# A change to a kernel

A Trainium2 kernel in raw Bass. Each change is traced through the code before it is run; then its result is given, and at the end why.

## The inputs

From the reference program:

~~~python
kernel_name = 'mk_gnn_preln_d2_gnn_r8_1206c7'
~~~

The reference program's inputs, by name, type and shape:

~~~text
x: float32 [12500, 256]
src: int32 [200000]
dst: int32 [200000]
edge_attr_16: float32 [200000, 16]
edge_attr_4: float32 [200000, 4]
L0_gnn_W_up0: float32 [64, 64]
L0_gnn_W_up1: float32 [64, 64]
L0_gnn_M1: float32 [16, 64]
L0_gnn_M2: float32 [64, 64]
L0_gnn_M3: float32 [64, 64]
L0_gnn_M4: float32 [64, 256]
L0_gnn_W_lin0: float32 [64, 64]
L0_gnn_W_lin1: float32 [64, 64]
L0_gnn_Wsc0: float32 [64, 64]
L0_gnn_Wsc1: float32 [64, 64]
L0_gnn_Wc0: float32 [64, 5]
L0_gnn_Wc1: float32 [64, 4]
L0_gnn_WB0: float32 [64, 64]
L0_gnn_WB1: float32 [64, 64]
L0_gnn_gamma0: float32 [64]
L0_gnn_beta0: float32 [64]
L0_gnn_gamma1: float32 [64]
L1_gnn_W1: float32 [256, 256]
L1_gnn_al1: float32 [4, 64]
L1_gnn_ar1: float32 [4, 64]
L1_gnn_b1: float32 [256]
L1_gnn_W2: float32 [256, 256]
L1_gnn_al2: float32 [4, 64]
L1_gnn_ar2: float32 [4, 64]
L1_gnn_b2: float32 [256]
~~~

## The kernel

This version passes the check below. Parts that the changes do not touch are left out, as marked.

~~~python
from contextlib import ExitStack
import numpy as np
import concourse.bass as bass
from concourse import mybir
F32, I32, BF16 = mybir.dt.float32, mybir.dt.int32, mybir.dt.bfloat16
ALU, ACT = mybir.AluOpType, mybir.ActivationFunctionType
X = mybir.AxisListType.X
P = 128
N, E, C, H, HID, R = 12500, 200000, 64, 4, 64, 16
D = 4 * C
NT = -(-N // P)
NP_ = NT * P
NPAIR = NT // 2
NQUAD = -(-NT // 4)
VALID = N - (NT - 1) * P
HALF = 4 * P
SBT = 32
SB = -(-E // (SBT * P))
T = SB * SBT
EP = T * P
# ... lines 21 to 33 stand in the diff
    def at(self, i, k=None, back=0):
        k = (self.per if k is None else k) - back * self.per
        return i * (self.per * self.inc) + (self.base + k * self.inc)
class Count:
    def __init__(self, sem):
        self.sem, self.n = sem, 0
# ... lines 40 to 43 left out
def bc(ap, dim, shape):
    return ap.unsqueeze(dim).to_broadcast(shape)
def col(ap, n):
    return bass.IndirectOffsetOnAxis(ap=ap[:, n:n + 1], axis=0)
# ... lines 48 to 53 left out
def program(nc, a, out):
    q = Shared()
    q.a, q.out, q.sems = a, out, []
    top = ExitStack()
    with top:
# ... lines 59 to 62 left out
        def sb(ctx, name, shape, dt=F32):
            return ctx.enter_context(nc.sbuf_tensor(unique(name), shape, dt))
# ... lines 65 to 71 left out
        q.sb, q.pb, q.sem = sb, pb, sem
        q.table0 = dram("table0", (NP_, D))
        q.table1 = dram("table1", (NP_, FR))
        q.hT_d = dram("hT_d", (P, 2, NP_))
        q.oT_d = dram("oT_d", (NQUAD, P, 4, 2 * P))
        q.x1_d = dram("x1_d", (NP_, D))
        q.er_d = dram("er_d", (NP_, H))
        q.sums0_x = dram("sums0", (4 * P + EP + 1, D))
# ... lines 80 to 86 stand in the diff
        q.ident = sb(top, "ident", [P, P])
        q.upper = sb(top, "upper", [P, P])
        q.lastpos = sb(top, "lastpos", [P, T])
        q.whole = sb(top, "whole", [P, T])
        q.seg_add, q.seg_back, q.seg_mul = (sb(top, "seg_" + n, [P, SB * H * (SBT + 1)], BF16) for n in ("add", "back", "mul"))
        q.samep = sb(top, "samep", [P, CH])
        q.chunk_node, q.chunk_at, q.chunk_head, q.chunk_fix = (sb(top, "chunk_" + n, [P, 1], I32) for n in ("node", "at", "head", "fix"))
        q.chunk_link = sb(top, "chunk_link", [P, H])
        q.chunk_whole = sb(top, "chunk_whole", [H, P])
        q.head_idx = sb(top, "head_idx", [TP, TG], I32)
        q.fix_idx = sb(top, "fix_idx", [TP, TG], I32)
        q.node_id = sb(top, "node_id", [P, P], I32)
        q.cut_idx = sb(top, "cut_idx", [P, P], I32)
        q.cut_f = sb(top, "cut_f", [P, P])
# ... lines 101 to 107 stand in the diff
        layer0_nodes(nc, q)
        node_edges(nc, q)
        layer0_edges(nc, q)
# ... lines 111 to 120 left out
def structure(nc, q):
    a, sb, pb = q.a, q.sb, q.pb
    line = a["dst_line"]
    with ExitStack() as c:
# ... lines 125 to 140 left out
        own = Count(q.sem("st_pool"))
        made = {}
        lay = [(src, dst, g0) for src, dst in ((lp, q.lastpos), (same, q.whole)) for g0 in range(0, TG, 4)]
        flat = lambda x: x[:, :, :].rearrange("p g e -> p (g e)")[:, ::-1]
        with nc.Block() as block:
            @block.gpsimd
            def _(eng):
                eng.iota(ii[:, :], pattern=[[1, P]], base=0, channel_multiplier=0).then_inc(s_io, 1)
                n = own.up(eng.memset(q.ident[:, :], 0.0))
                eng.wait_ge(own.sem, n)
                eng.affine_select(out=q.ident[:, :], in_=q.ident[:, :], compare_op=ALU.not_equal, fill=1.0, base=0,
                                  pattern=[[-1, P]], channel_multiplier=1).then_inc(s_id, 1)
                n = own.up(eng.memset(q.upper[:, :], 1.0))
                eng.wait_ge(own.sem, n)
# ... lines 155 to 161 stand in the diff
            def _(eng):
                eng.memset(q.eps_c[:, :], EPS)
                eng.memset(q.unit[:, 0:H], 1.0)
                eng.memset(q.unit[:, H:], 0.0)
# ... lines 166 to 171 left out
                n = dv.up(eng.tensor_tensor(same[:, :, :], d[:, :, :], dn[:, :, :], ALU.is_equal))
                eng.tensor_tensor(wh[:, :].unsqueeze(2), dp[:, :, 0:1], d[:, :, P - 1:P], ALU.is_equal)
                eng.tensor_tensor(link[:, :].unsqueeze(2), dp[:, :, 0:1], d[:, :, 0:1], ALU.is_equal)
                ends = d[:, :, P - 1:P]
                eng.tensor_scalar(hi_i[:, :].unsqueeze(2), ends, 7, None, ALU.logical_shift_right)
                k = dv.up(eng.tensor_scalar(lo_i[:, :].unsqueeze(2), ends, 127, None, ALU.bitwise_and))
# ... lines 178 to 222 left out
            def _(eng):
# ... lines 224 to 227 left out
                for x in range(2):
                    eng.dma_start(q.er_start.rearrange("(p x e) h -> x p (e h)", p=P, x=2)[x, :, :], z[:, :]).then_inc(s_z, 16)
                eng.dma_start(q.sums0_x[4 * P + EP:, :], z[0:1, 0:D]).then_inc(s_z, 16)
                eng.wait_ge(s_z, 48)
            @block.tensor
            def _(eng):
# ... lines 234 to 243 left out
                for x, (src, dst, g0) in enumerate(lay):
                    eng.wait_ge(dv.sem, max(made["lp"] if src is lp else made["whole"], made["lay"][x - 2] if x > 1 else 0))
                    for g in range(g0, min(g0 + 4, TG)):
                        ins = eng.transpose(ps[x % 2][:, g % 4, 0:TP], src[:, g, :], q.ident[:TP, :TP])
                    ins.then_inc(s_lp, 1)
def layer0_nodes(nc, q):
    a, sb, pb = q.a, q.sb, q.pb
    line = a["dst_line"]
    B, XB, W = 3, 5, SBT + 1
    with ExitStack() as c:
        wup = sb(c, "wup", [P, 2, P])
        x = [sb(c, f"x{b}", [P, 2, D]) for b in range(XB)]
        z = [sb(c, f"z{b}", [P, 2, D]) for b in range(2)]
        st, mv, rs = (sb(c, n, [P, 2, 2, w]) for n, w in (("st", 6), ("mv", 2), ("rs", 1)))
        ends = [sb(c, f"ends{b}", [P, 2, P], I32) for b in range(2)]
# ... lines 259 to 267 stand in the diff
        s_x = [q.sem(f"n0_x{b}") for b in range(XB)]
        s_tab, s_hts = ([q.sem(f"n0_{n}{b}") for b in range(B)] for n in ("tab", "hts"))
        s_c, s_seg = q.sem("n0_c"), q.sem("n0_seg")
# ... lines 271 to 275 left out
        with nc.Block() as block:
            @block.sync
            def _(eng):
# ... lines 279 to 281 left out
                for j in range(2):
                    for h in range(2):
                        eng.dma_start(wup[h * C:(h + 1) * C, j, h * C:(h + 1) * C],
                                      a[f"L0_gnn_W_up{min(2 * j + h, 1)}"]).then_inc(s_w, 16)
                for i in range(NPAIR + 1):
                    if i < NPAIR:
                        if i + XB < NPAIR:
                            eng.wait_ge(s_z, i + 1)
                            eng.dma_start(x[i % XB][:, :, :], xin[i + XB, :, :, :]).then_inc(s_x[i % XB], 16)
                        eng.wait_ge(s_h, i + 1)
# ... lines 292 to 298 stand in the diff
                for b in range(B):
                    n = (NPAIR - b + B - 1) // B
                    eng.wait_ge(s_hts[b], 16 * n)
# ... lines 302 to 311 left out
            def _(eng):
# ... lines 313 to 324 left out
                along = q.samep[:, :].rearrange("p (s t) -> p s t", t=SBT)
                def segments(x):
                    if x == 0:
                        eng.memset(adds[:, :, :, 0:1], -BIG)
                        eng.memset(backs[:, :, :, 0:1], -BIG)
                        eng.memset(muls[:, :, :, 0:1], 0.0)
# ... lines 331 to 337 stand in the diff
                    elif x <= 2 * H:
                        eng.tensor_scalar(adds[:, :, x - H - 1, 1:], along, BIG, -BIG, ALU.mult, ALU.add)
                    elif x <= 3 * H:
                        eng.tensor_scalar(backs[:, :, x - 2 * H - 1, 1:], along[:, :, ::-1], BIG, -BIG, ALU.mult, ALU.add)
# ... lines 342 to 351 stand in the diff
                        n = dv.up(eng.tensor_tensor(first[:, :], first[:, :], base[:, :], ALU.add))
                        eng.wait_ge(dv.sem, n)
                        eng.tensor_copy(q.chunk_head[:, :], first[:, :])
# ... lines 355 to 359 left out
                for i in range(NPAIR):
# ... lines 361 to 372 left out
                    here = slice(2 * i, 2 * i + 2)
# ... lines 374 to 376 left out
                    eng.tensor_reduce(q.upto[:, here], le[:, :, :], X, ALU.add).then_inc(s_le, 1)
# ... lines 378 to 424 left out
def node_edges(nc, q):
    sb, pb = q.sb, q.pb
    with ExitStack() as c:
        cum, cut, cnt, beg, non = (sb(c, n, [P, P]) for n in ("cum_e", "cut_e", "cnt_e", "beg_e", "non_e"))
        tr = pb(c, "tr", [P, 3, 512])[:, :, 0:P]
        line = lambda o: q.behind_d[o:o + P * P].rearrange("(t e) -> t e", e=P)
        s_cut, s_cutT, s_cum, s_out, s_in, s_made, s_T = (q.sem("ne_" + n) for n in ("cut", "cutT", "cum", "out", "in", "made", "T"))
        dv = Count(q.sem("ne_dv"))
        with nc.Block() as block:
# ... lines 434 to 458 left out
            def _(eng):
# ... lines 460 to 464 left out
                eng.transpose(tr[:H, 2, :], q.chunk_link[:, :], q.ident[:, :]).then_inc(s_T, 1)
            @block.sync
            def _(eng):
                eng.wait_ge(s_cum, 1)
                eng.dma_start(line(1), cum[:, :]).then_inc(s_out, 16)
                eng.dma_start(q.behind_d[0:1], non[0, 0:1]).then_inc(s_out, 16)
                eng.wait_ge(s_out, 32)
                eng.dma_start(beg[:, :], line(0)).then_inc(s_in, 16)
def layer0_edges(nc, q):
    a, sb, pb = q.a, q.sb, q.pb
    B = 4
    K = 2 * B
    with ExitStack() as c:
# ... lines 478 to 480 left out
        at = sb(c, "at", [4 * R, 2, HALF])
        sh = sb(c, "sh", [P, B, 8, 4])
        ix = sb(c, "ix", [P, B, 8], I32)
        gb = sb(c, "gb", [P, B, 8, 4, C])
# ... lines 485 to 501 left out
        s_g = [Signal(q.sem(f"g{g}"), per=8, inc=16) for g in range(B)]
        s_mm = Signal(q.sem("mm"), per=6)
        s_si = Signal(q.sem("si"), per=6)
        s_mm.base = s_si.base = 4
        s_pt = Signal(q.sem("pt"), per=K)
        s_ts = Signal(q.sem("ts"), per=K)
# ... lines 508 to 511 left out
        s_sum = Signal(q.sem("sum"), per=K, ahead=1)
        s_ev = Signal(q.sem("ev"), per=K, ahead=1)
        s_st = [Signal(q.sem(f"st{k}"), per=2, inc=16, ahead=1) for k in range(4)]
        dv = Signal(q.sem("dv"), per=K * 4 + K // 2 * 3, ahead=1)
        out_v = q.sums0_x[0:4 * P + EP, :].rearrange("(b j p) c -> b p j c", j=4, p=P)
# ... lines 517 to 524 left out
        with nc.Block() as block:
            @block.sync
            def _(eng):
                for s in s_st:
                    eng.sem_inc(s.sem, s.base)
                def features(i, m):
                    eng.dma_start(at[:, m, :], a["rbf"][i * 2 + m, :, :]).then_inc(s_at[m].sem, 16)
                def rows(i, g):
# ... lines 533 to 535 left out
                def body(i, last):
                    for k in range(1, K + 1):
                        eng.wait_ge(s_ev.sem, s_ev.at(i, k - 1))
                        eng.nop(nofuse=True)
                        eng.dma_start(out_v[i * K + (k - 1), :, :, :], ost[:, (k - 1) % 4, :, :]).then_inc(s_st[(k - 1) % 4].sem, 16)
                        if k in (4, 8) and not last:
                            eng.wait_ge(s_mm.sem, s_mm.at(i, radial[k]))
                            eng.nop(nofuse=True)
                            features(i + 2, k // 4 - 1)
                        if k % 2 == 1 and not last:
                            eng.wait_ge(s_g[group(k)].sem, s_g[group(k)].at(i))
                            eng.nop(nofuse=True)
                            rows(i + 1, group(k))
                        if k % 2 == 0 and not last:
                            eng.wait_ge(s_msg.sem, s_msg.at(i, k))
                            eng.nop(nofuse=True)
                            harmonics(i + 1, group(k))
# ... lines 553 to 568 left out
                over(eng, body)
                eng.wait_ge(s_ev.sem, s_ev.at(SB - 1, K))
                eng.dma_start(out_v[SB * K, :, :, :], ost[:, K % 4, :, :]).then_inc(s_st[K % 4].sem, 16)
                eng.wait_ge(s_st[0].sem, s_st[0].at(SB - 1) + 16)
                for s in s_st[1:]:
                    eng.wait_ge(s.sem, s.at(SB - 1))
                for m in range(2):
                    eng.wait_ge(s_at[m].sem, 16 * (SB + 1))
            @block.gpsimd
            def _(eng):
                def body(i, last):
                    for g in range(B):
# ... lines 581 to 587 stand in the diff
                over(eng, body)
            @block.tensor
            def _(eng):
                eng.sem_inc(s_sum.sem, s_sum.base - 1)
# ... lines 592 to 605 left out
                def sums(i, k):
# ... lines 607 to 611 left out
                    ins.then_inc(s_sum.sem, 1)
# ... lines 613 to 622 left out
                def body(i, last):
                    for k in range(1, K + 1):
                        if not (last and k == K):
                            eng.wait_ge(s_use.sem, s_use.at(i, k - 1))
                            if k in (4, 8):
                                eng.wait_ge(s_si.sem, s_si.at(i, radial[k] - 1))
                            eng.nop(nofuse=True)
                            paths(k + 1)
                        sums(i, k - 1)
                        if k in radial and not (last and k > 2):
                            eng.wait_ge(s_si.sem, s_si.at(i, radial[k] - 1))
                            if k in (4, 8):
                                m = k // 4 - 1
                                eng.wait_ge(s_at[m].sem, s_at[m].at(i, 1))
                                eng.nop(nofuse=True)
                                first_layer(m)
                            else:
                                eng.nop(nofuse=True)
                                next_layer((k - 1) % 4)
# ... lines 642 to 644 left out
            def _(eng):
                eng.sem_inc(s_ev.sem, s_ev.base - 1)
                eng.sem_inc(s_sel.sem, s_sel.base)
# ... lines 648 to 655 left out
                def choose(i, k):
                    eng.wait_ge(s_sq.sem, s_sq.at(i, k))
                    eng.wait_ge(s_sum.sem, s_sum.at(i, k - 4))
# ... lines 659 to 665 left out
                def evac(i, k):
                    eng.wait_ge(s_sum.sem, s_sum.at(i, k))
                    eng.wait_ge(s_st[k % 4].sem, s_st[k % 4].at(i, k // 4))
# ... lines 669 to 679 left out
                def body(i, last):
                    for k in range(1, K + 1):
                        if not (last and k == K):
                            squares(i, k + 1)
                            if k % 2 == 0:
                                eng.wait_ge(s_sh[group(k + 1)].sem, s_sh[group(k + 1)].at(i + k // K))
                            scaled(i, k + 1)
                            choose(i, k + 1)
                        evac(i, k - 1)
                        if k in radial and not (last and k > 2):
                            eng.wait_ge(s_mm.sem, s_mm.at(i, radial[k]))
                            silu({0: r[0][:, :, :], 1: r[1][:, :, :], 2: r3[:, 1 - pair(k), :, :]}[k % 4])
# ... lines 692 to 694 left out
            def _(eng):
                eng.sem_inc(s_use.sem, s_use.base - 1)
                eng.memset(m1[:, :], 0.0)
                eng.memset(m23[:, :, :], 0.0).then_inc(s_wz, 1)
                eng.sem_inc(dv.sem, dv.base)
# ... lines 700 to 703 left out
                eng.sem_inc(s_msg.sem, s_msg.base - 1)
                eng.wait_ge(s_w, 160)
                eng.tensor_scalar(m4[:, 3 * C:D], m4[:, 3 * C:D], float(np.float32(1.0) / np.sqrt(np.float32(3.0))), None, ALU.mult).then_inc(s_m4, 1)
# ... lines 707 to 710 left out
                def body(i, last):
                    n = 0
                    def own(ins):
                        nonlocal n
                        n += 1
                        ins.then_inc(dv.sem, 1)
                        return n
                    for k in range(1, K + 1):
                        g, b = group(k), k % 4
                        o = 4 * ((k - 1) % 2)
                        ts = slice(o, o + 4)
                        x0 = gb[:, g, ts, 0, :]
                        x1 = gb[:, g, ts, 1:4, :]
                        s1 = bc(sh[:, g, ts, 1:4], 3, [P, 4, 3, C])
# ... lines 725 to 731 stand in the diff
                        total(i, k - 1)
                        eng.wait_ge(s_ts.sem, s_ts.at(i, k))
                        k2 = own(eng.tensor_tensor(w[:, :, 1, :], x0, w[:, :, 1, :], ALU.mult))
                        if k % 2 == 1:
                            eng.wait_ge(dv.sem, dv.at(i, k1))
                            k3 = own(eng.tensor_tensor(qd[:, :, :], dots[:, :, 0, :], dots[:, :, 1, :], ALU.add))
                        eng.wait_ge(s_msg.sem, s_msg.at(i, k - 2))
                        own(eng.tensor_tensor(y[:, :, 1:4, :], x1, bc(w[:, :, 2, :], 2, [P, 4, 3, C]), ALU.mult))
                        if k % 2 == 1:
                            eng.wait_ge(dv.sem, dv.at(i, k3))
                            k6 = own(eng.tensor_tensor(qd[:, :, :], qd[:, :, :], dots[:, :, 2, :], ALU.add))
                        eng.wait_ge(s_sum.sem, s_sum.at(i, k - 4))
                        eng.wait_ge(dv.sem, dv.at(i, k2))
                        own(eng.tensor_tensor(msg[:, b, :, 1:4, :], bc(w[:, :, 1, :], 2, [P, 4, 3, C]), s1, ALU.mult))
                        own(eng.tensor_tensor(y[:, :, 0, :], x0, w[:, :, 0, :], ALU.mult))
                        eng.wait_ge(dv.sem, dv.at(i, k6))
                        eng.tensor_tensor(msg[:, b, :, 0, :], qd[:, ts, :], w[:, :, 3, :], ALU.mult).then_inc(s_use.sem, 1)
                    assert n == dv.per
                over(eng, body)
                total(SB - 1, K)
def stitch(nc, q):
    sb, pb = q.sb, q.pb
    CK = T // 4
    with ExitStack() as c:
        tl, hd = (sb(c, n, [TP, TG, D]) for n in ("tl", "hd"))
# ... lines 757 to 759 left out
        s_tl, s_hd, s_fix, s_in, s_tev, s_out, s_fin = (q.sem("s0_" + n) for n in ("tl", "hd", "fix", "in", "tev", "out", "fin"))
# ... lines 761 to 767 left out
        with nc.Block() as block:
            @block.sync
            def _(eng):
                eng.dma_start(tl[:, :, :], q.sums0.rearrange("(g p e) c -> p g e c", p=TP, e=P)[:, :, P - 1, :]).then_inc(s_tl, 16)
            @block.vector
            def _(eng):
                eng.memset(cb[:, :, 0:1], 0.0)
                def carried(x, j):
                    ts = slice(x * CK, (x + 1) * CK)
# ... lines 777 to 785 left out
                def joined(x, gs):
                    src = ps[(len(pairs) + x) % 2][:TP, :, :]
                    rows = hd[:, gs[0]:gs[-1] + 1, 0:D]
                    eng.wait_ge(s_out, x + 1)
                    if x == 0:
                        eng.wait_ge(s_hd, 16 * TG)
                    eng.tensor_tensor(rows, rows, src.rearrange("p (g j) c -> p g (j c)", j=2), ALU.add).then_inc(s_fin, 1)
# ... lines 793 to 801 left out
            def _(eng):
                eng.wait_ge(s_tl, 16)
# ... lines 804 to 824 left out
            def _(eng):
                def tails_across(x, gs):
                    eng.wait_ge(s_in, x + 1)
                    eng.activation(tT[:, :, across(gs)].rearrange("p j (g t) -> p g j t", t=TP),
                                   ps[x % 2][:, :, 0:TP].rearrange("p (g j) t -> p g j t", j=2), ACT.Copy).then_inc(s_tev, 1)
# ... lines 830 to 832 left out
            def _(eng):
# ... lines 834 to 836 left out
                for x, gs in enumerate(pairs):
                    eng.wait_ge(s_fin, x + 1)
                    for g in gs:
                        eng.indirect_dma_start(out=q.sums0_x, element_offset=q.spare, out_offset=col(q.fix_idx, g), in_=hd[:, g, :],
                                               in_offset=None, bounds_check=EP - 1, oob_is_err=False).then_inc(s_fix, 16)
                eng.wait_ge(s_fix, 16 * TG)
def chunk_stitch(nc, q, name):
    sb, pb = q.sb, q.pb
    with ExitStack() as c:
        tl, hd = (sb(c, n, [P, GR]) for n in ("tl", "hd"))
# ... lines 847 to 855 left out
        s_tl, s_hd, s_fix, s_max, s_cm, s_cmT, s_fac, s_exp, s_row, s_dif = (
            q.sem(f"{name}_{n}") for n in ("tl", "hd", "fix", "max", "cm", "cmT", "fac", "exp", "row", "dif"))
        s_gm, s_ff, s_tl2, s_in, s_dT, s_tev, s_cb, s_out, s_cd, s_cdT, s_fin = (
            q.sem(f"{name}_{n}") for n in ("gm", "ff", "tl2", "in", "dT", "tev", "cb", "out", "cd", "cdT", "fin"))
        dv = Count(q.sem(f"{name}_dv"))
        by_head = lambda y: y.rearrange("p (h c) -> p h c", c=C)
        AL, FH, FC = range(3)
# ... lines 863 to 869 stand in the diff
                eng.wait_ge(s_fin, 1)
                eng.indirect_dma_start(out=q.sums1_x, out_offset=col(q.chunk_fix, 0), in_=hd[:, :], in_offset=None,
                                       bounds_check=EP - 1, oob_is_err=False).then_inc(s_fix, 16)
                eng.wait_ge(s_fix, 16)
            @block.vector
            def _(eng):
# ... lines 876 to 878 left out
                eng.tensor_copy(by_head(hs[:, :]), bc(q.ident[:H, :H], 2, [H, H, C]))
# ... lines 880 to 888 left out
                eng.tensor_tensor(rows4[:, AL, :], tl[:, D + H:GR], pc[:, H:2 * H], ALU.subtract).then_inc(s_row, 1)
# ... lines 890 to 898 left out
                eng.tensor_tensor(by_head(tl[:, 0:D]), by_head(tl[:, 0:D]), bc(rows4[:, AL, :], 2, [P, H, C]), ALU.mult).then_inc(s_tl2, 1)
# ... lines 900 to 918 left out
            def _(eng):
                eng.wait_ge(s_tl, 16)
                eng.transpose(pm[:H, 0:P], tl[:, D + H:GR], q.ident[:, :]).then_inc(s_max, 1)
# ... lines 922 to 932 left out
                eng.transpose(pd[:H, 0:P], tl[:, D:D + H], q.ident[:, :]).then_inc(s_dT, 1)
# ... lines 934 to 952 left out
def layer0_update(nc, q):
    a, sb, pb = q.a, q.sb, q.pb
    RB = 3
    with ExitStack() as c:
# ... lines 957 to 961 left out
        rows = [sb(c, f"rows{b}", [P, 4, D]) for b in range(RB)]
# ... lines 963 to 975 left out
        s_st = [q.sem(f"up_st{b}") for b in range(2)]
# ... lines 977 to 982 left out
        with nc.Block() as block:
            @block.sync
            def _(eng):
                eng.wait_ge(s_wz, 1)
                for h in range(2):
# ... lines 988 to 993 left out
                    for k, n in enumerate(("gamma0", "beta0", "gamma1")):
                        eng.dma_start(gmm[half(h), k:k + 1], a["L0_gnn_" + n].unsqueeze(1)).then_inc(s_w, 16)
# ... lines 996 to 1003 left out
                for g in range(NQUAD):
# ... lines 1005 to 1008 left out
                    eng.dma_start(q.oT_d[g, :, :, 0:width(g)], oT[g % 2][:, :, 0:width(g)]).then_inc(s_st[g % 2], 16)
# ... lines 1010 to 1013 left out
                for b in range(2):
                    eng.wait_ge(s_st[b], 16 * ((NQUAD - b + 1) // 2))
# ... lines 1016 to 1120 left out
            def _(eng):
# ... lines 1122 to 1134 left out
                def results(g):
# ... lines 1136 to 1144 left out
                    if g > 1:
                        eng.wait_ge(s_st[g % 2], 16 * (g // 2))
# ... lines 1147 to 1158 left out
def layer0_norm_and_gat_nodes(nc, q):
    a, sb, pb = q.a, q.sb, q.pb
    B = 3
    with ExitStack() as c:
# ... lines 1163 to 1183 left out
        with nc.Block() as block:
            @block.sync
            def _(eng):
# ... lines 1187 to 1196 left out
                for g in range(NQUAD + 2):
# ... lines 1198 to 1205 left out
                    if g > 1:
                        y = g - 2
                        eng.wait_ge(s_f, y + 1)
                        eng.dma_start(nodes(q.table1, y), f[y % 2][:, 0:size(y), 0:FR]).then_inc(s_tab[y % 2], 16)
                        eng.dma_start(nodes(q.er_d, y), f[y % 2][:, 0:size(y), FR:GR]).then_inc(s_tab[y % 2], 16)
# ... lines 1211 to 1215 left out
            def _(eng):
                for g in range(NQUAD):
                    eng.wait_ge(s_f, g + 1)
                    for i, t in enumerate(tiles_of(g)):
                        eng.indirect_dma_start(out=q.er_start, out_offset=col(q.first_idx, t), in_=f[g % 2][:, i, FR:GR],
                                               in_offset=None, bounds_check=EP - 1, oob_is_err=False).then_inc(s_sc[g % 2], 16)
# ... lines 1222 to 1224 left out
            def _(eng):
                eng.memset(bias[:, D:], 0.0)
                eng.wait_ge(s_w, 64)
                for k in range(2):
                    n = dv.up(eng.tensor_tensor(wt[:, :, :], we[:, :, 0:D], bc(alr[:, k, :], 1, [P, 2, D]), ALU.mult))
                    eng.wait_ge(dv.sem, n)
                    eng.tensor_reduce(we[:, :, D + k * H:D + (k + 1) * H],
                                      wt[:, :, :].rearrange("p j (h c) -> p j h c", c=C), X, ALU.add).then_inc(s_we, 1)
# ... lines 1233 to 1256 left out
                def results(g):
# ... lines 1258 to 1262 left out
                    eng.tensor_tensor(f[g % 2][:, 0:m, :], pF[:, 0:m, 0:GR], bc(bias[:, :], 1, [P, m, GR]), ALU.add).then_inc(s_f, 1)
# ... lines 1264 to 1326 left out
def gat_output(nc, q, n):
    a, sb, pb = q.a, q.sb, q.pb
    B, F = 4, 3
    with ExitStack() as c:
        rd = sb(c, "rd", [P, 2, 4, H])
        rows = [sb(c, f"rows{b}", [P, 4, GR]) for b in range(B)]
# ... lines 1333 to 1353 left out
        with nc.Block() as block:
            @block.sync
            def _(eng):
                if n == 1:
# ... lines 1358 to 1361 left out
                    for g in range(NQUAD):
                        eng.wait_ge(s_f, g + 1)
                        eng.dma_start(nodes(q.table1, g), f[g % F][:, 0:size(g), 0:FR]).then_inc(s_tab[g % F], 16)
                        eng.dma_start(nodes(q.er_d, g), f[g % F][:, 0:size(g), FR:GR]).then_inc(s_tab[g % F], 16)
# ... lines 1366 to 1378 left out
            def _(eng):
# ... lines 1380 to 1385 left out
                def scatter(g):
                    eng.wait_ge(s_f, g + 1)
                    for i, t in enumerate(tiles_of(g)):
                        eng.indirect_dma_start(out=q.er_start, out_offset=col(q.first_idx, t), in_=f[g % F][:, i, FR:GR],
                                               in_offset=None, bounds_check=EP - 1, oob_is_err=False).then_inc(s_sc[g % F], 16)
# ... lines 1391 to 1403 left out
            def _(eng):
# ... lines 1405 to 1420 left out
                def elu(g):
# ... lines 1422 to 1425 left out
                    else:
# ... lines 1427 to 1431 left out
                        eng.tensor_tensor(u, u, x1[g % B][:, 0:m, C:D].rearrange("p t (x c) -> p t c x", c=C), ALU.add).then_inc(s_u, 1)
                if n == 1:
                    eng.memset(bias[:, D:], 0.0)
                    eng.wait_ge(s_w, 64)
                    for k in range(2):
                        m = dv.up(eng.tensor_tensor(wt[:, :, :], we[:, :, 0:D], bc(alr[:, k, :], 1, [P, 2, D]), ALU.mult))
                        eng.wait_ge(dv.sem, m)
                        eng.tensor_reduce(we[:, :, D + k * H:D + (k + 1) * H],
                                          wt[:, :, :].rearrange("p j (h c) -> p j h c", c=C), X, ALU.add).then_inc(s_we, 1)
                        eng.wait_ge(s_we, k + 1)
                def results(g):
# ... lines 1443 to 1447 left out
                    eng.tensor_tensor(f[g % F][:, 0:m, :], pF[:, 0:m, 0:GR], bc(bias[:, :], 1, [P, m, GR]), ALU.add).then_inc(s_f, 1)
# ... lines 1449 to 1472 left out
            if n == 1:
                @block.tensor
                def _(eng):
# ... lines 1476 to 1483 left out
                    def features(g):
# ... lines 1485 to 1487 left out
                        for i in range(size(g)):
                            for j in range(2):
                                ins = eng.matmul(pF[:, i, 0:GR], hT[g % 2][:, j, i * P:(i + 1) * P], we[:, j, :], start=j == 0, stop=j == 1)
# ... lines 1491 to 1495 left out
                        if g > 0:
                            features(g - 1)
def gat_edges(nc, q, n):
# ... lines 1499 to 1509 stand in the diff
        same = sb(c, f"same_g{n}", [P, SBT])
        acc = sb(c, f"acc_g{n}", [P, D])
        nm = lambda x: f"{x}_g{n}"
        s_ini, s_ch, s_held, s_none = (q.sem(nm(x)) for x in ("ini", "ch", "held", "none"))
        s_ix = [Signal(q.sem(nm(f"ix{p}")), inc=16) for p in range(B)]
        s_g = [Signal(q.sem(nm(f"g{p}")), per=SBT, inc=16) for p in range(B)]
        s_d = Signal(q.sem(nm("d")))
        s_w = Signal(q.sem(nm("w")))
        s_den = Signal(q.sem(nm("den")))
        s_seg = Signal(q.sem(nm("seg")), ahead=1)
# ... lines 1520 to 1526 stand in the diff
            @block.sync
            def _(eng):
                def indices(s, p):
                    eng.dma_start(ix[:, p, :], a["src_chunks"].rearrange("p (s t) -> s p t", t=SBT)[s, :, :]).then_inc(s_ix[p].sem, 16)
                def body(s, i, p, last):
                    if not last:
                        eng.wait_ge(s_g[p].sem, s_g[p].at(i))
# ... lines 1534 to 1576 stand in the diff
                    eng.wait_ge(s_d.sem, s_d.at(s))
                    eng.activation(ww[:, :, :], ee[:, :, :], ACT.Exp).then_inc(s_w.sem, 1)
                    eng.wait_ge(s_den.sem, s_den.at(s))
                    for k, y in enumerate((dn, mm_)):
                        ins = eng.activation(gb[:, p, :, D + k * H:D + (k + 1) * H], y[:, :, 1:].rearrange("p h t -> p t h"), ACT.Copy)
                    ins.then_inc(s_seg.sem, 1)
                eng.sem_inc(s_seg.sem, s_seg.base)
                with eng.Fori(0, SB // B) as i:
                    for p in range(B):
                        body(i * B + p, p)
# ... lines 1587 to 1593 stand in the diff
                        made += 1
                        ins.then_inc(s_dv, 1)
                        return made
                    def after(k):
                        eng.wait_ge(s_dv, k)
                    rows = gb[:, p, :, :]
                    here = bass.ds(s * SBT, SBT)
                    add_m, back_m, mul_m = (y[:, bass.ds(s * (H * W), H * W)] for y in (q.seg_add, q.seg_back, q.seg_mul))
                    eng.wait_ge(s_sum.sem, s_sum.at(s, 0))
                    eng.nop(nofuse=True)
                    eng.sem_clear(s_dv)
# ... lines 1605 to 1614 stand in the diff
                    k_mm = own(eng.tensor_tensor_scan(flat(mm_)[:, ::-1], back_m, flat(fs)[:, ::-1], -BIG, ALU.add, ALU.max))
                    after(k_mm)
                    eng.tensor_tensor(ee[:, :, :], ee[:, :, :], mm_[:, :, :], ALU.subtract).then_inc(s_d.sem, 1)
                    eng.wait_ge(s_w.sem, s_w.at(s))
                    k_acc = own(eng.tensor_tensor(acc[:, :].rearrange("p (h c) -> p h c", c=C),
# ... lines 1620 to 1646 stand in the diff
                eng.memset(dn[:, :, :], 0.0)
                eng.memset(mm_[:, :, :], -BIG)
# ... lines 1649 to 1661 stand in the diff
    from concourse import mybir as _mybir
    from concourse.bass_utils import run_bass_kernel_spmd as _run
    by_plane = lambda y: _np.concatenate([y[:, :C], y[:, C:].reshape(-1, C, 3).transpose(0, 2, 1).reshape(-1, 3 * C)], axis=1)
    x = by_plane(_np.asarray(inputs["x"]))
    src, dst = _np.asarray(inputs["src"]), _np.asarray(inputs["dst"])
    pad = EP - E
    srcp = _np.concatenate([src, _np.zeros(pad + SPARE * 1024, src.dtype)])
    dstp = _np.concatenate([dst, _np.full(pad, N, dst.dtype)])
    rbf = _np.concatenate([_np.asarray(inputs["edge_attr_16"]), _np.zeros((pad + SPARE * 1024, R), _np.float32)])
    sh = _np.concatenate([_np.asarray(inputs["edge_attr_4"]), _np.zeros((pad + SPARE * 1024, 4), _np.float32)])
# ... lines 1672 to 1678 stand in the diff
        "sh": sh.reshape(EP // 1024 + SPARE, 8, P, 4).transpose(0, 2, 1, 3).reshape(-1, P, 32),
    }
    for k, v in inputs.items():
        if k[:2] in ("L0", "L1"):
            arrays[k] = _np.asarray(v)
    arrays["L1_gnn_W1"] = by_plane(arrays["L1_gnn_W1"].T).T
    arrays = {k: _np.ascontiguousarray(v) for k, v in arrays.items()}
    nc = _bacc.Bacc("TRN2", target_bir_lowering=False, num_devices=1)
    a = {k: nc.dram_tensor("in_" + k, v.shape, _mybir.dt.from_np(v.dtype), kind="ExternalInput").ap() for k, v in arrays.items()}
# ... lines 1688 to 1691 left out
~~~

## The check

Each version is built for the chip and then run in the instruction-level simulator with its race detector on. The run must end, and the outputs must be finite and agree with the reference within bounds. A version can fail by a data race, a semaphore race, a deadlock, NaN or inf, wrong values, a read of memory that it has not written, or a refusal by the build. The simulator fills memory that was never written with NaN and refuses most reads of bytes that still belong to an earlier tile. The race detector takes semaphore waits and drains, with what follows from them, as order. Queue order serves between TensorE's matmuls and transposes, except in the row-tile case below; on another engine it does not order a compute instruction's write after an earlier compute instruction's read, whatever the distance. It also counts as data races, when nothing orders them, two engines on one PSUM bank and 32-partition quadrant, reads included; two matmuls from different row tiles of one tiling mode into one bank and quadrant; and two Pool instructions in which different Q7 cores both read or both write the same 16 partitions, the cores being counted from each operand's start partition. A wait on an engine's compute instruction covers its earlier compute instructions. Most reads of SBUF or PSUM bytes last written under another tensor's name are refused, padding included.

## Change 1, to the kernel above

~~~diff
--- before.py
+++ after.py
@@ -21,13 +21,17 @@
 TG = 14
 TP = T // TG
 CH = EP // P
+CE = -(-E // P)
+EC = P * CE
+LAST = CE - (SB - 1) * SBT
+FILLED = min(8, CE - (T - 8))
 GR = D + 2 * H
 FR = D + H
 SPARE = 4
 BIG = 1.0e30
 SKIP = float(1 << 22)
 EPS = 1e-5
-assert NT % 2 == 0 and T == TG * TP and EP == P * CH and T % 8 == 0 and SB % 2 == 1
+assert FILLED > 0 and 0 < LAST <= SBT and EC <= EP and NT % 2 == 0 and T == TG * TP and EP == P * CH and T % 8 == 0 and SB % 2 == 1
 class Signal:
     def __init__(self, sem, per=1, inc=1, ahead=0):
         self.sem, self.per, self.inc, self.base = sem, per, inc, ahead * per * inc
@@ -80,7 +84,7 @@
         q.sums0 = q.sums0_x[4 * P:4 * P + EP, :]
         q.spare = 4 * P * D
         q.sums1_x = dram("sums1", (EP + 1, GR))
-        q.sums1 = q.sums1_x[0:EP, :]
+        q.sums1 = q.sums1_x[0:EC, :]
         q.er_start = dram("er_start", (EP, H))
         q.behind_d = dram("behind", (1 + P * P,))
         q.iota_f = sb(top, "iota_f", [P, P])
@@ -101,7 +105,7 @@
         q.upto = sb(top, "upto", [P, P])
         q.row_idx = sb(top, "row_idx", [P, P], I32)
         q.first_idx = sb(top, "first_idx", [P, P], I32)
-        q.unit = sb(top, "unit", [1, 2 * H])
+        q.unit = sb(top, "unit", [P, 2 * H])
         q.eps_c = sb(top, "eps_c", [P, 1])
         q.stat = sb(top, "stat", [P, 4])
         structure(nc, q)
@@ -155,7 +159,7 @@
                 eng.affine_select(out=q.upper[:, :], in_=q.upper[:, :], compare_op=ALU.is_gt, fill=0.0, base=0,
                                   pattern=[[1, P]], channel_multiplier=-1).then_inc(s_up, 1)
                 eng.iota(fi_i[:, :], pattern=[[TP * P, TG]], base=0, channel_multiplier=P).then_inc(s_fi, 1)
-                eng.iota(q.chunk_at[:, :], pattern=[[1, 1]], base=-1, channel_multiplier=CH)
+                eng.iota(q.chunk_at[:, :], pattern=[[1, 1]], base=-1, channel_multiplier=CE)
                 eng.iota(q.node_id[:, :], pattern=[[P, P]], base=0, channel_multiplier=1).then_inc(s_nid, 1)
                 eng.wait_ge(s_nid, 1)
             @block.vector
@@ -259,9 +263,9 @@
         le = sb(c, "le", [P, 2, P])
         hT = [sb(c, f"hT{b}", [P, 2, 2 * P]) for b in range(B)]
         up = [sb(c, f"up{b}", [P, 2, D]) for b in range(B)]
-        lead = sb(c, "lead", [P, CH])
+        lead = sb(c, "lead", [P, CE])
         first, base, cut = (sb(c, n, [P, 1]) for n in ("first", "base", "cut"))
-        c0, c1 = (sb(c, n, [P, CH], I32) for n in ("c0", "c1"))
+        c0, c1 = (sb(c, n, [P, CE], I32) for n in ("c0", "c1"))
         pT = [pb(c, f"pT{b}", [P, 2, 2 * P]) for b in range(2)]
         pU = [pb(c, f"pU{b}", [P, 2, D]) for b in range(2)]
         s_wz, s_w = q.sem("n0_wz"), q.sem("n0_w")
@@ -292,7 +296,7 @@
                         eng.dma_start(q.hT_d[:, :, i * 2 * P:(i + 1) * 2 * P], hT[i % B][:, :, :]).then_inc(s_hts[i % B], 16)
                     if i == 1:
                         for y, o in ((c0, 1), (c1, 0)):
-                            eng.dma_start(y[:, :], line[o:o + EP].rearrange("(p e) -> p e", p=P)).then_inc(s_c, 16)
+                            eng.dma_start(y[:, :], line[o:o + EC].rearrange("(p e) -> p e", p=P)).then_inc(s_c, 16)
                     if i > 0:
                         eng.wait_ge(s_up, i)
                         eng.dma_start(table[i - 1, :, :, :], up[(i - 1) % B][:, :, :]).then_inc(s_tab[(i - 1) % B], 16)
@@ -331,7 +335,8 @@
                         eng.memset(lead[:, 0:1], 1.0)
                         eng.wait_ge(s_c, 32)
                         eng.tensor_copy(q.chunk_node[:, :], c0[:, 0:1])
-                        eng.tensor_tensor(q.samep[:, :], c0[:, :], c1[:, :], ALU.is_equal).then_inc(s_seg, 1)
+                        eng.memset(q.samep[:, CE:], 0.0)
+                        eng.tensor_tensor(q.samep[:, 0:CE], c0[:, :], c1[:, :], ALU.is_equal).then_inc(s_seg, 1)
                     elif x <= H:
                         eng.wait_ge(s_seg, 1)
                         eng.tensor_copy(muls[:, :, x - 1, 1:], along)
@@ -342,10 +347,10 @@
                     elif x == 3 * H + 1:
                         eng.tensor_copy(base[:, :], q.chunk_at[:, :])
                         eng.tensor_scalar(cut[:, :], q.samep[:, 0:1], -SKIP, SKIP, ALU.mult, ALU.add)
-                        eng.tensor_tensor_scan(lead[:, 1:], q.samep[:, 1:], q.samep[:, 1:], 1.0, ALU.mult, ALU.mult).then_inc(s_seg, 1)
+                        eng.tensor_tensor_scan(lead[:, 1:], q.samep[:, 1:CE], q.samep[:, 1:CE], 1.0, ALU.mult, ALU.mult).then_inc(s_seg, 1)
                     elif x == 3 * H + 2:
                         eng.wait_ge(s_seg, 2)
-                        eng.tensor_tensor(q.chunk_link[:, :], q.samep[:, 0:1].to_broadcast([P, H]), lead[:, CH - 1:CH].to_broadcast([P, H]), ALU.mult)
+                        eng.tensor_tensor(q.chunk_link[:, :], q.samep[:, 0:1].to_broadcast([P, H]), lead[:, CE - 1:CE].to_broadcast([P, H]), ALU.mult)
                         eng.tensor_reduce(first[:, :], lead[:, :], X, ALU.add).then_inc(s_seg, 1)
                     else:
                         eng.wait_ge(s_seg, 3)
@@ -581,7 +586,7 @@
                         eng.wait_ge(s_ix[g].sem, s_ix[g].at(i))
                         eng.wait_ge(s_use.sem, s_use.at(i, 2 * g + 2, back=1))
                         eng.nop(nofuse=True)
-                        for j in range(8):
+                        for j in range(FILLED if last and g == B - 1 else 8):
                             eng.indirect_dma_start(out=gb[:, g, j, :, :].rearrange("p a c -> p (a c)"), out_offset=None,
                                                    in_=q.table0[:, :],
                                                    in_offset=bass.IndirectOffsetOnAxis(ap=ix[:, g, j:j + 1], axis=0)).then_inc(s_g[g].sem, 16)
@@ -725,7 +730,7 @@
                         w = pt[k % 2][:, :, :].rearrange("p t (a c) -> p t a c", c=C)
                         y = tmp[:, k % 2, :, :, :]
                         if k % 2 == 1:
-                            eng.wait_ge(s_g[g].sem, s_g[g].at(i))
+                            eng.wait_ge(s_g[g].sem, s_g[g].at(i, FILLED if last and g == B - 1 else 8))
                             eng.wait_ge(s_sh[g].sem, s_sh[g].at(i))
                             eng.wait_ge(dv.sem, dv.at(i, n))
                             k1 = own(eng.tensor_tensor(dots[:, :, :, :], gb[:, g, :, 1:4, :], bc(sh[:, g, :, 1:4], 3, [P, 8, 3, C]), ALU.mult))
@@ -863,7 +868,7 @@
         with nc.Block() as block:
             @block.sync
             def _(eng):
-                eng.dma_start(tl[:, :], q.sums1.rearrange("(p e) c -> p e c", p=P)[:, CH - 1, :]).then_inc(s_tl, 16)
+                eng.dma_start(tl[:, :], q.sums1.rearrange("(p e) c -> p e c", p=P)[:, CE - 1, :]).then_inc(s_tl, 16)
             @block.gpsimd
             def _(eng):
                 eng.indirect_dma_start(out=hd[:, :], out_offset=None, in_=q.sums1_x, in_offset=col(q.chunk_head, 0)).then_inc(s_hd, 16)
@@ -1499,11 +1504,11 @@
     a, sb, pb = q.a, q.sb, q.pb
     NQ, B, W = SBT // 4, 3, SBT + 1
     with ExitStack() as c:
-        held = sb(c, f"held{n}", [P, H, CH])
+        held = sb(c, f"held{n}", [P, H, CE])
         ini = sb(c, f"ini{n}", [P, H])
         ix = sb(c, f"ix_g{n}", [P, B, SBT], I32)
         gb = sb(c, f"gb_g{n}", [P, B, SBT, GR])
-        ch = gb[:, B - 1, :, :].rearrange("p t f -> p (t f)")[:, 0:CH * H]
+        ch = gb[:, B - 1, :, :].rearrange("p t f -> p (t f)")[:, 0:CE * H]
         ee, dn = (sb(c, f"{x}{n}", [P, H, W]) for x in ("ee", "dn"))
         fs, mm_, ww = (pb(c, f"{x}{n}", [P, H, W]) for x in ("fs", "mm_", "ww"))
         wv = [pb(c, f"wv{k}_{n}", [P, 4, D]) for k in range(2)]
@@ -1520,7 +1525,8 @@
         s_sum = Signal(q.sem(nm("sum")), per=NQ, ahead=2)
         s_st = [Signal(q.sem(nm(f"st{p}")), per=NQ, inc=16, ahead=1) for p in range(B)]
         s_dv = q.sem(nm("dv"))
-        out_v = q.sums1.rearrange("(p x j) c -> x p j c", p=P, j=4)
+        out_v = q.sums1.rearrange("(p e) c -> p e c", p=P)
+        quads = lambda last: [slice(t, min(t + 4, LAST if last else SBT)) for t in range(0, LAST if last else SBT, 4)]
         flat = lambda y: y[:, :, :].rearrange("p h t -> p (h t)")
         assert SB % B == 1
         with nc.Block() as block:
@@ -1534,43 +1540,45 @@
                         eng.nop(nofuse=True)
                         indices(i * B + (p + B), p)
                     eng.wait_ge(s_seg.sem, s_seg.at(s))
-                    for k in range(1, NQ + 1):
-                        eng.wait_ge(s_sum.sem, s_sum.at(s, k))
+                    for k, ts in enumerate(quads(last)):
+                        eng.wait_ge(s_sum.sem, s_sum.at(s, k + 1))
                         eng.nop(nofuse=True)
-                        eng.dma_start(out_v[s * NQ + (k - 1), :, :, :], gb[:, p, 4 * k - 4:4 * k, :]).then_inc(s_st[p].sem, 16)
+                        eng.dma_start(out_v[:, bass.ds(s * SBT + 4 * k, ts.stop - ts.start), :], gb[:, p, ts, :]).then_inc(s_st[p].sem, 16)
                 for s in s_st:
                     eng.sem_inc(s.sem, s.base)
                 for p in range(B):
                     indices(p, p)
-                eng.dma_start(ch, q.er_start.rearrange("(p e) h -> p (e h)", p=P)).then_inc(s_ch, 16)
-                eng.dma_start(q.sums1_x[EP:, 0:D], a[f"L1_gnn_b{n}"].unsqueeze(0)).then_inc(s_none, 16)
-                eng.dma_start(q.sums1_x[EP:, D:GR], q.unit[:, :]).then_inc(s_none, 16)
+                eng.dma_start(ch, q.er_start[0:EC, :].rearrange("(p e) h -> p (e h)", p=P)).then_inc(s_ch, 16)
+                eng.dma_start(q.sums1_x[EC:, 0:D], a[f"L1_gnn_b{n}"].unsqueeze(0).to_broadcast([EP + 1 - EC, D])).then_inc(s_none, 16)
+                eng.dma_start(q.sums1_x[EC:EP, D:GR].rearrange("(p r) c -> p r c", p=P), bc(q.unit[:, :], 1, [P, (EP - EC) // P, GR - D])).then_inc(s_none, 16)
+                eng.dma_start(q.sums1_x[EP:, D:GR], q.unit[0:1, :]).then_inc(s_none, 16)
                 with eng.Fori(0, SB // B) as i:
                     for p in range(B):
                         body(i * B + p, i, p, False)
                 body(SB - 1, SB // B, 0, True)
                 for p in range(1, B):
                     eng.wait_ge(s_ix[p].sem, s_ix[p].at(SB // B))
-                for p in range(B):
-                    eng.wait_ge(s_st[p].sem, s_st[p].at(SB // B - (p > 0)))
-                eng.wait_ge(s_none, 32)
+                eng.wait_ge(s_st[0].sem, s_st[0].at(SB // B, len(quads(True))))
+                for p in range(1, B):
+                    eng.wait_ge(s_st[p].sem, s_st[p].at(SB // B - 1))
+                eng.wait_ge(s_none, 48)
             @block.gpsimd
             def _(eng):
-                def body(s, i, p):
+                def body(s, i, p, tiles):
                     if p == B - 1:
                         eng.wait_ge(s_held, H)
                     eng.wait_ge(s_ix[p].sem, s_ix[p].at(i))
                     eng.wait_ge(s_st[p].sem, s_st[p].at(i, back=1))
                     eng.wait_ge(s_sum.sem, s_sum.at(s, 1, back=2))
                     eng.nop(nofuse=True)
-                    for j in range(SBT):
+                    for j in range(tiles):
                         eng.indirect_dma_start(out=gb[:, p, j, 0:FR], out_offset=None, in_=q.table1[:, :],
                                                in_offset=bass.IndirectOffsetOnAxis(ap=ix[:, p, j:j + 1], axis=0)).then_inc(s_g[p].sem, 16)
                 eng.indirect_dma_start(out=ini[:, :], out_offset=None, in_=q.er_d, in_offset=col(q.chunk_node, 0)).then_inc(s_ini, 16)
                 with eng.Fori(0, SB // B) as i:
                     for p in range(B):
-                        body(i * B + p, i, p)
-                body(SB - 1, SB // B, 0)
+                        body(i * B + p, i, p, SBT)
+                body(SB - 1, SB // B, 0, LAST)
             @block.scalar
             def _(eng):
                 def body(s, p):
@@ -1587,7 +1595,7 @@
                 body(SB - 1, 0)
             @block.vector
             def _(eng):
-                def body(s, i, p):
+                def body(s, i, p, tiles):
                     made = 0
                     def own(ins):
                         nonlocal made
@@ -1605,10 +1613,11 @@
                     k_same = own(eng.tensor_copy(same[:, :], q.samep[:, here]))
                     eng.wait_ge(s_seg.sem, s_seg.at(s, back=1))
                     k_in = own(eng.tensor_copy(ee[:, :, 0:1], mm_[:, :, SBT:W]))
-                    eng.wait_ge(s_g[p].sem, s_g[p].at(i))
-                    k_el = own(eng.tensor_tensor(ee[:, :, 1:], rows[:, :, D:FR].rearrange("p t h -> p h t"), held[:, :, here], ALU.add))
+                    eng.wait_ge(s_g[p].sem, s_g[p].at(i, tiles))
+                    k_el = own(eng.tensor_tensor(ee[:, :, 1:1 + tiles], rows[:, 0:tiles, D:FR].rearrange("p t h -> p h t"),
+                                                 held[:, :, bass.ds(s * SBT, tiles)], ALU.add))
                     after(k_el)
-                    k_el = own(eng.scalar_tensor_tensor(ee[:, :, 1:], ee[:, :, 1:], 0.2, ee[:, :, 1:], ALU.mult, ALU.max))
+                    k_el = own(eng.scalar_tensor_tensor(ee[:, :, 1:1 + tiles], ee[:, :, 1:1 + tiles], 0.2, ee[:, :, 1:1 + tiles], ALU.mult, ALU.max))
                     after(k_el)
                     k_fs = own(eng.tensor_tensor_scan(flat(fs), add_m, flat(ee), -BIG, ALU.add, ALU.max))
                     after(k_fs)
@@ -1620,27 +1629,28 @@
                                                   gb[:, (p - 1) % B, SBT - 1, 0:D].rearrange("p (h c) -> p h c", c=C),
                                                   ww[:, :, 0:1].to_broadcast([P, H, C]), ALU.mult))
                     def weighted(k):
-                        f = rows[:, 4 * k:4 * k + 4, 0:D].rearrange("p t (h c) -> p t h c", c=C)
-                        w = ww[:, :, 1 + 4 * k:5 + 4 * k].rearrange("p h t -> p t h")
-                        return eng.tensor_tensor(wv[k % 2][:, :, :].rearrange("p t (h c) -> p t h c", c=C), f, bc(w, 3, [P, 4, H, C]), ALU.mult)
+                        m = min(4, tiles - 4 * k)
+                        f = rows[:, 4 * k:4 * k + m, 0:D].rearrange("p t (h c) -> p t h c", c=C)
+                        w = ww[:, :, 1 + 4 * k:1 + 4 * k + m].rearrange("p h t -> p t h")
+                        return eng.tensor_tensor(wv[k % 2][:, 0:m, :].rearrange("p t (h c) -> p t h c", c=C), f, bc(w, 3, [P, m, H, C]), ALU.mult)
                     k_w = own(weighted(0))
                     after(k_acc)
                     k_dn = own(eng.tensor_tensor(ww[:, :, 0:1], ww[:, :, 0:1], dn[:, :, SBT:W], ALU.mult))
                     after(k_dn)
                     eng.tensor_tensor_scan(flat(dn), mul_m, flat(ww), 0.0, ALU.mult, ALU.add).then_inc(s_den.sem, 1)
                     k_row = k_same
-                    for t in range(SBT):
+                    for t in range(tiles):
                         k, j = divmod(t, 4)
                         behind = acc[:, :] if t == 0 else rows[:, t - 1, 0:D]
                         after(max(k_row, k_w))
                         ins = eng.scalar_tensor_tensor(rows[:, t, 0:D], behind, same[:, t:t + 1], wv[k % 2][:, j, :], ALU.mult, ALU.add)
-                        if t == SBT - 1:
+                        if t == tiles - 1:
                             ins.then_inc(s_sum.sem, 2)
                         else:
                             k_row = own(ins)
                         if j == 0 and k == 0:
                             k_w = own(weighted(1))
-                        elif j == 0 and k + 1 < NQ:
+                        elif j == 0 and 4 * (k + 1) < tiles:
                             weighted(k + 1).then_inc(s_sum.sem, 1)
                 eng.sem_inc(s_sum.sem, s_sum.base)
                 eng.memset(gb[:, B - 1, SBT - 1, 0:D], 0.0)
@@ -1649,13 +1659,13 @@
                 eng.wait_ge(s_ini, 16)
                 eng.wait_ge(s_ch, 16)
                 for h in range(H):
-                    ins = eng.tensor_tensor_scan(held[:, h, :], q.samep[:, :], ch.rearrange("p (e h) -> p e h", h=H)[:, :, h], ini[:, h:h + 1], ALU.mult, ALU.add)
+                    ins = eng.tensor_tensor_scan(held[:, h, :], q.samep[:, 0:CE], ch.rearrange("p (e h) -> p e h", h=H)[:, :, h], ini[:, h:h + 1], ALU.mult, ALU.add)
                     ins.then_inc(s_held, 1)
                 eng.wait_ge(s_held, H)
                 with eng.Fori(0, SB // B) as i:
                     for p in range(B):
-                        body(i * B + p, i, p)
-                body(SB - 1, SB // B, 0)
+                        body(i * B + p, i, p, SBT)
+                body(SB - 1, SB // B, 0, LAST)
 def kernel(**inputs):
     import numpy as _np
     import concourse.bacc as _bacc
@@ -1672,7 +1682,7 @@
     arrays = {
         "x": _np.concatenate([x, _np.zeros((NP_ - N, D), x.dtype)]),
         "src_cols": srcp.reshape(EP // 1024 + SPARE, 8, P).transpose(0, 2, 1),
-        "src_chunks": _np.concatenate([srcp[:EP].reshape(P, CH), _np.zeros((P, 2 * SBT), src.dtype)], axis=1),
+        "src_chunks": _np.concatenate([srcp[:EC].reshape(P, CE), _np.zeros((P, CH - CE + 2 * SBT), src.dtype)], axis=1),
         "dst_rows": dstp.reshape(T, P),
         "dst_line": _np.concatenate([_np.full(1, -1, dst.dtype), dstp, _np.full(1, -2, dst.dtype)]),
         "rbf": rbf.reshape(-1, 2, 2, 2, 2 * P, R).transpose(0, 1, 3, 5, 2, 4).reshape(-1, 4 * R, HALF),
~~~

### Trace

1. Hunks in order.
   - Constants `CE`, `EC`, `LAST`, `FILLED` and an assert.
   - `q.sums1` becomes `sums1_x[0:EC]`.
   - `q.unit` goes from one partition to 128.
   - The `chunk_at` iota steps by `CE`.
   - `lead`, `c0`, `c1` narrow to `CE`, and the `line` loads to `EC`.
   - `samep[:, CE:]` gets a memset; the rest compares `CE` columns.
   - The `lead` scan and `chunk_link` use `CE`.
   - Layer 0 gathers and the `s_g` wait shorten in the last group.
   - The `tl` load uses column `CE - 1`.
   - `gat_edges`: `held`, `ch`, `out_v`, `quads`, filler DMAs, final waits, gathers, element ops, weighted sums, `held` scan.
   - Host `src_chunks` is repacked.

2. Numbers. E = 200000, SBT = 32, so SB = 49, T = 1568, EP = 200704, CH = 1568. CE = 1563, EC = 200064, LAST = 1563 - 48*32 = 27, FILLED = min(8, 1563 - 1560) = 3. The assert holds: TG*TP = 14*112 = 1568, SB is odd, EC <= EP.

3. Is all of `samep` written before it is read? `along` views all 1568 columns. The memset writes 1563..1567 and the compare writes 0..1562 with `.then_inc(s_seg, 1)`. The readers pass `eng.wait_ge(s_seg, 1)`, which covers the earlier memset on that engine. The loads `line[1:1+EC]` and `line[0:EC]` fit in EP + 2, and the leading -1 makes position 0 a start. `lead[:, 1:]` has 1562 elements, as does `samep[:, 1:CE]`.

4. Do the chunk indices agree? `chunk_at` is p*1563 - 1, `first` is from 1 to 1563, so the head row is p*1563 + first - 1, below EC. The tail load takes row p*1563 + 1562, the same packing. `chunk_node` is the dst at p*1563; host `src_chunks` reshapes `srcp[:EC]` to (128, 1563), padded by 5 + 64 columns to 1632 = 51*32, so the `(s t)` view still divides. Rows of `sums1` stay the linear edge position, so node indices built on edge positions need no change. The lines that finish `chunk_fix` are left out.

5. Layer 0 short gather. In the last pass i = 48 and g = 3, three DMAs are issued, each adding 16. Vector waits for 48*128 + 48, exactly the total after them, so no partial count can meet it. `dots` reads all eight slots of `gb[:, 3]`. Slots 3..7 hold pass 47's rows, written under the same name and completed before vector's `s_g.at(47)`, so they are finite. Tiles 1563..1567 are pure padding: destination N, with `sh` and `rbf` appended as zeros. Sync waits on `s_g.at(i)` only under `not last`. No printed line needs all eight in the last group.

6. Filler rows. Rows EC..EP number 641. The bias DMA writes columns 0:256 of all 641 rows from a zero-step source, which may repeat. The unit DMA writes 640 rows as [128, 5, 8]; `bc(q.unit, 1, ...)` gives [128, 5, 8]. The third writes row EP. The three destinations are disjoint, and `out_v` ends below EC. `q.unit` is memset across its partitions by the unchanged `q.unit[:, 0:H]` and `q.unit[:, H:]`. Three DMAs reach 48, and `eng.wait_ge(s_none, 48)` matches. A read of row EP - 1 for dummy node 12500 therefore meets written finite data.

7. Output slices. `quads(False)` gives eight slices of four; `quads(True)` gives starts 0, 4, ..., 24, seven slices, the last 24:27. In the final body the store covers columns 1536 + 24 to 1563, inside the row of CE. For s = 47 the end is 1536, so the loop's dynamic slices stay in range.

8. `s_sum` counts. A full body does `weighted(2..7)`, six increments, then +2, eight in all. The last body with tiles = 27: at t = 0 `weighted(1)`; at k = 1..5 the test 4(k+1) < 27 holds (24 < 27), so `weighted(2..6)` gives five; k = 6 gives 28, no. With +2 the total is seven, and sync's last wait is k + 1 = 7. Does each value mean its quad is done? The first increment comes from `weighted(2)`, issued after row t = 4, so rows 0..3 are covered. The fifth comes after row 20, covering quad 4. The final +2 follows row 26, covering quads 5 and 6.

9. PSUM `wv` reuse in the last body. `weighted(6)` has m = min(4, 27 - 24) = 3 and is issued after row 20, which waited on row 19, the last reader of `wv[0]` for k = 4. Row 24 waits on `k_row` from row 23, an instruction later than `weighted(6)` on the same engine, so that write is covered. Rows 24..26 read j = 0..2, all freshly written.

10. Do the stale positions 28..32 of `ee` leak? They hold pass 47's differences, finite and written. The scans and Exp still run over all 33. For the reverse scan, position 27 takes its state through the mask of `samep` column 1563, which is 0, so the term is state - 1e30 and real positions are untouched. Within a head the forward scans run away from the real positions, and the masks at position 0 (`-BIG` in `adds`, 0.0 in `muls`) cut off the next head. The stale entries themselves are at most their own running maximum, so Exp stays bounded. Their `dn` and `mm_` are copied to slots 27..31 of `gb[:, 0]`, never stored.

11. Can that ACT copy race with the older store of slots 27..31? The store of s = 45 read them. Gpsimd waits `s_st[p].at(i, back=1)` before gathering; vector waits `s_g.at(16, 27)` = 16*512 + 432, the exact total; vector then raises `s_d`, on which ACT waits. The order follows although no gather now writes those slots.

12. Closing waits. `s_st[0].at(16, 7)` is base 128 + 2048 + 112, matching 16 bodies of eight and one of seven. `s_st[1]` and `s_st[2]` use index 15, sixteen bodies. `s_dv` is cleared only after `s_sum.at(s, 0)`; every body before the last gives the full eight. The carry into s = 48 reads `gb[:, 2, 31]`, written by a full body.

13. Operands. `ch` needs 1563*4 = 6252 elements of 32*264 = 8448. The `held` scan uses 1563 columns on every operand; `held[..., ds(1536, 27)]` ends at 1563. The broadcast source is in DRAM, and the three-dim DMA from `unit` has partitions leading on the SBUF side. `held` and `lead` shrink, so space does not grow.

14. Weighing. No fault was found. The riskiest new access is the partial final body: stale `ee` tails are closed by `eng.memset(q.samep[:, CE:], 0.0)`, and possible reads of rows past EC by the filler DMAs with `s_none` at 48. What remains is the left-out code, which might use `CH` or the old row packing. The forecast is a pass.

Verdict before the run: it passes the check (chance of passing: 88 in 100).

### Result

The version passed the check. It also gave the right result on a Trainium2 chip.

## Why change 1 passed

A near version was refused by the build:

~~~text
ValueError: Cannot broadcast partition dimension for SBTensorHandle or PSumTensorHandle
  line 1698, in kernel: program(nc, a, out)
  line 121, in program: gat_edges(nc, q, n)
  line 1533, in gat_edges: @block.sync
  line 1553, in _: eng.dma_start(q.sums1_x[EC:, D:GR], q.unit[:, :].to_broadcast([EP + 1 - EC, GR - D])).then_inc(s_none, 16)
~~~

From that version to this one:

~~~diff
--- before.py
+++ after.py
@@ -106,5 +106,5 @@
         q.row_idx = sb(top, "row_idx", [P, P], I32)
         q.first_idx = sb(top, "first_idx", [P, P], I32)
-        q.unit = sb(top, "unit", [1, 2 * H])
+        q.unit = sb(top, "unit", [P, 2 * H])
         q.eps_c = sb(top, "eps_c", [P, 1])
         q.stat = sb(top, "stat", [P, 4])
@@ -1551,5 +1551,6 @@
                 eng.dma_start(ch, q.er_start[0:EC, :].rearrange("(p e) h -> p (e h)", p=P)).then_inc(s_ch, 16)
                 eng.dma_start(q.sums1_x[EC:, 0:D], a[f"L1_gnn_b{n}"].unsqueeze(0).to_broadcast([EP + 1 - EC, D])).then_inc(s_none, 16)
-                eng.dma_start(q.sums1_x[EC:, D:GR], q.unit[:, :].to_broadcast([EP + 1 - EC, GR - D])).then_inc(s_none, 16)
+                eng.dma_start(q.sums1_x[EC:EP, D:GR].rearrange("(p r) c -> p r c", p=P), bc(q.unit[:, :], 1, [P, (EP - EC) // P, GR - D])).then_inc(s_none, 16)
+                eng.dma_start(q.sums1_x[EP:, D:GR], q.unit[0:1, :]).then_inc(s_none, 16)
                 with eng.Fori(0, SB // B) as i:
                     for p in range(B):
@@ -1561,5 +1562,5 @@
                 for p in range(1, B):
                     eng.wait_ge(s_st[p].sem, s_st[p].at(SB // B - 1))
-                eng.wait_ge(s_none, 32)
+                eng.wait_ge(s_none, 48)
             @block.gpsimd
             def _(eng):
~~~

The change leaves 641 rows of `sums1_x` (EC = 200064 to EP = 200704 inclusive) outside the per-chunk stores, and filler DMAs write them. The bias part repeats one row of a DRAM tensor, `a[f"L1_gnn_b{n}"].unsqueeze(0).to_broadcast([EP + 1 - EC, D])`. The other 8 columns come from `q.unit`, which lies in SBUF, where the first dimension is the partition.

The near version wrote `q.unit[:, :].to_broadcast([EP + 1 - EC, GR - D])` from a `[1, 2 * H]` tile, which asks one partition to stand for 641. The build refused: "Cannot broadcast partition dimension for SBTensorHandle or PSumTensorHandle". That rule comes from the message. The Trainium skill's SBUF page fits it: a compute operand takes its partitions from dim 0, stepping exactly one row.

The passing version makes the tile `[P, 2 * H]`. The existing memsets, over `[:, 0:H]` and `[:, H:]`, then fill all 128 partitions. The repeat moves to a free dimension, `bc(q.unit[:, :], 1, [P, (EP - EC) // P, GR - D])`, which is [128, 5, 8] for 640 rows. `q.unit[0:1, :]` writes row EP. With three DMAs of 16, `eng.wait_ge(s_none, 48)` waits for all of them; 32 would no longer be the total.

The trace in hindsight. Step 6 decided it, with step 13: 640 rows as [128, 5, 8], the single last row, a DRAM source for the bias repeat, and 48 on `s_none`. The trace did not say that broadcasting the partition itself is refused.

Recounting gives the same values: 641 filler rows, 48*128 + 48 for the short gather, seven `s_sum` increments in the last body, and 128 + 2048 + 112 on `s_st[0]`.

Step 4 left `chunk_fix` to unseen lines, and step 6 assumed which row the dummy node reads. The pass settles the doubt in step 14 that left-out code still needs the old packing, as far as this check shows.

To carry over. When a DMA must repeat an SBUF tile over many DRAM rows, check that the repeat lies in a free dimension and that every source partition is written. Recount the completion wait when the write is split into more DMAs.
